# A change to a kernel

A Trainium2 kernel in raw Bass. Each change is traced through the code before it is run; then its result is given, and at the end why.

## The inputs

From the reference program:

~~~python
kernel_name = 'mk_conv_preact_d2_conv_nchw128_3c73a5'
~~~

The reference program's inputs, by name, type and shape:

~~~text
x: float32 [8, 128, 256, 256]
L0_conv_theta_s: float32 [128, 2]
L0_conv_w_dw: float32 [128]
L0_conv_w_pw: float32 [128, 128]
L1_conv_w_c1: float32 [128, 512]
L1_conv_b_c1: float32 [128]
L1_conv_bn1_g: float32 [128]
L1_conv_bn1_b: float32 [128]
L1_conv_dw_w: float32 [128, 1, 3, 3]
L1_conv_dw_b: float32 [128]
L1_conv_gn_g: float32 [128]
L1_conv_gn_b: float32 [128]
L1_conv_pw1_w: float32 [128, 128]
L1_conv_pw1_b: float32 [128]
L1_conv_pw2_w: float32 [128, 128]
L1_conv_pw2_b: float32 [128]
L1_conv_w_c2: float32 [512, 128]
L1_conv_b_c2: float32 [512]
L1_conv_bn2_g: float32 [512]
L1_conv_bn2_b: float32 [512]
~~~

## The kernel

This version passes the check below. Parts that the changes do not touch are left out, as marked.

~~~python
import itertools
from contextlib import ExitStack
import concourse.bass as bass
from concourse import mybir
F32 = mybir.dt.float32
BF16 = mybir.dt.bfloat16
ALU = mybir.AluOpType
ACT = mybir.ActivationFunctionType
P = 128
B, H, W = 8, 256, 256
HH, HW = H // 2, W // 2
G = 4
BANK = 512
ROWS = 8
CH = ROWS * W
NCH = H // ROWS
SLOTS = 4
NG = NCH // SLOTS
HELD = 6
ARENA = 51300
HC = CH // 4
# ... lines 22 to 41 left out
def preact_kernel(nc, x, theta_s, w_dw, w_pwT, w_c1T, b_c1, bn1_g, bn1_b, dw_w, dw_b, gn_g, gn_b,
# ... lines 43 to 45 left out
    with ExitStack() as ctx:
        def sb(name, shape, dt=F32):
            return ctx.enter_context(nc.sbuf_tensor(name, shape, dt))
        def sem(name):
            return ctx.enter_context(nc.semaphore(name))
# ... lines 51 to 101 left out
        v_buf = [cut(CH) for _ in range(2)]
        x1_buf = [cut(CH) for _ in range(SLOTS)]
        ahead = [cut(CH) for _ in range(SLOTS)]
        x1_in = [cut(CH) for _ in range(SLOTS)]
        x1_more = [cut(CH) for _ in range(HELD - SLOTS)]
        squares = cut(CH // 2).bitcast(BF16)
# ... lines 108 to 112 left out
        bands, c1T = (four(x1_buf[0][:, k * (4 * P):(k + 1) * (4 * P)]) for k in range(2))
# ... lines 114 to 130 left out
        y_buf = [cut(CH) for _ in range(SLOTS)]
# ... lines 132 to 169 left out
                return [(tap, 0) for tap in DVE_TAPS if tap not in HEAD_PE_TAPS]
            return [(tap, PE_ROWS if tap == PE_TAP else 0) for tap in DVE_TAPS]
        def early(t):
            return 2 if t < HEAD else EARLY
        def tap_weight(dy, dx):
            return taps[:, 3 * dy + dx:3 * dy + dx + 1]
        def tap_order(s):
            late = [(s - 2, i) for i in range(early(s - 2), len(dve_taps(s - 2)) + 1)]
            soon = [(s - 1, i) for i in range(early(s - 1))]
            pairs = itertools.zip_longest(late, soon)
            return [op for pair in pairs for op in pair if op and 0 <= op[0] < TILES]
        TAP_COUNT = {}
        for s_ in range(TILES + 2):
            for t_, i_ in tap_order(s_):
                TAP_COUNT[t_, i_] = len(TAP_COUNT) + 1
        def o_made(t):
            return TAP_COUNT[t, len(dve_taps(t))]
        def norm_step(s):
            return (s - NT - 2) // NT if s >= NT + 2 and (s - 2) % NT == 0 and s < TILES + NT else None
        def banks(half):
            return ps[:, 2 * half:2 * half + 2, :].rearrange("p a n -> p (a n)")
        def slot(s):
            return ring[:, 1 + s * ROWS:1 + (s + 1) * ROWS, :]
        params_in, late_in = sem("params_in"), sem("late_in")
        passed = sem("passed")
        consts_made = sem("consts_made")
        setup_done = sem("setup_done")
        primed = sem("primed")
        dve_step = sem("dve_step")
        mom_ready, gmom_ready = sem("mom_ready"), sem("gmom_ready")
        var_ready, std_ready = sem("var_ready"), sem("std_ready")
        vec_ready, vec_done = sem("vec_ready"), sem("vec_done")
        shift_ready, c1_ready = sem("shift_ready"), sem("c1_ready")
        bn1_ready, ln_ready, bn2_ready = sem("bn1_ready"), sem("ln_ready"), sem("bn2_ready")
        cov_ready, cov_done = sem("cov_ready"), sem("cov_done")
        slot_in = [sem(f"slot_in{s}") for s in range(SLOTS)]
        ahead_in = [sem(f"ahead_in{s}") for s in range(SLOTS)]
        first_in = [sem(f"first_in{s}") for s in range(SLOTS)]
        x1_loaded = [sem(f"x1_loaded{s}") for s in range(SLOTS)]
        bias0_ready = sem("bias0_ready")
        u_up, v_done, v_left = sem("u_up"), sem("v_done"), sem("v_left")
        top_copied, bottom_copied = sem("top_copied"), sem("bottom_copied")
        dw_acc, warmed = sem("dw_acc"), sem("warmed")
        y_added, y_ready = sem("y_added"), sem("y_ready")
        y1_loaded = [sem(f"y1_loaded{k}") for k in range(2)]
        h2_loaded = [sem(f"h2_loaded{k}") for k in range(2)]
        x_counted, x_added, x_summed = sem("x_counted"), sem("x_added"), sem("x_summed")
        x_in_psum, u_done = sem("x_in_psum"), sem("u_done")
        conv_done, x1_ready, sq_done = sem("conv_done"), sem("x1_ready"), sem("sq_done")
        c1_done, y1_ready, y1_counted = sem("c1_done"), sem("y1_ready"), sem("y1_counted")
        h_ready, dw_put, o_squared = sem("h_ready"), sem("dw_put"), sem("o_squared")
        pool_step, w_ready, product_made = sem("pool_step"), sem("w_ready"), sem("product_made")
        pe_tapped = sem("pe_tapped")
        pw1_done, a_ready, pw2_done, h2_ready = sem("pw1_done"), sem("a_ready"), sem("pw2_done"), sem("h2_ready")
        hT_done, hT_ready = sem("hT_done"), sem("hT_ready")
        gram_done, gram_added = sem("gram_done"), sem("gram_added")
        c2_done, g_ready, s_done = sem("c2_done"), sem("g_ready"), sem("s_done")
        x1_stored = [sem(f"x1_stored{s}") for s in range(SLOTS)]
        y1_stored = [sem(f"y1_stored{k}") for k in range(2)]
        h2_stored = [sem(f"h2_stored{k}") for k in range(4)]
        out_stored = [sem(f"out_stored{s}") for s in range(SLOTS)]
        def nth(t, back=0):
            return t + (1 + LEAD - back)
        def first_chunk(g, s):
# ... lines 234 to 241 stand in the diff
            return isinstance(b, int) and b == B - 1
        CONSTS = 7
        PARAMS = [(theta[:, :], theta_s), (wdw[:, :], w_dw), (c1T[:, :, :], w_c1T), (taps[:, :], dw_w),
                  (c2T[:, :, :], w_c2T), (pwT, w_pwT)]
        LATE_PARAMS = [(bc1[:, :], b_c1), (bn1[:, 0:1], bn1_g), (bn1[:, 1:2], bn1_b), (bdw[:, :], dw_b),
                       (gn[:, 0:1], gn_g), (gn[:, 1:2], gn_b), (pw1T[:, :], pw1_wT), (bpw1[:, :], pw1_b),
                       (pw2T[:, :], pw2_wT), (bpw2[:, :], pw2_b), (bc2[:, :], b_c2), (bn2[:, 0, :], bn2_g),
                       (bn2[:, 1, :], bn2_b)]
        def wait_alone(eng, value, *sems):
            for s_ in sems:
                eng.wait_ge(s_, value)
            eng.sem_inc(passed, 1)
        block = ctx.enter_context(nc.Block())
        @block.sync
        def _(sp):
            def load_x_ahead(b, g, s):
                wait_alone(sp, nth(b * NCH + g * SLOTS + s, SLOTS), x_counted, x_summed)
                sp.dma_start(ahead[s], x[b, :, bass.ds((g * SLOTS + s) * CH, CH)]).then_inc(ahead_in[s], 16)
            def load_ring(b, g, s, first=False):
                t = b * NCH + g * SLOTS + s
                if s == SLOTS - 1 and not first:
                    wait_alone(sp, b * (NG - 1) + g, top_copied)
                wait_alone(sp, nth(t * 2 + 1, 2 * SLOTS), x_in_psum)
                sp.wait_ge(u_done, nth(t, SLOTS if s == SLOTS - 1 else SLOTS - 1))
                sp.dma_start(slot(s), x[b, :, bass.ds((g * SLOTS + s) * CH, CH)]
                             .rearrange("p (r c) -> p r c", c=W)).then_inc(slot_in[s], 16)
            def load_x1(b, j, s):
                n = j * SLOTS + s
                if isinstance(j, int) and n < HELD:
                    return
                if not (isinstance(j, int) and n < HELD + SLOTS):
                    wait_alone(sp, nth(b * NCH + n, SLOTS), c1_done)
                elif final(b):
                    wait_alone(sp, nth(b * NCH + s - SLOTS), c1_done)
                else:
                    wait_alone(sp, nth(b * NCH + s + NCH), sq_done)
                    wait_alone(sp, b * (16 * NG) + (16 * NG + 32), x1_stored[s])
                wait_alone(sp, b * (16 * NG) + (j * SLOTS + s - HELD) // SLOTS * 16 + 32 if isinstance(j, int) else
                           b * (16 * NG) + (j + (s - HELD) // SLOTS) * 16 + 32, x1_stored[(s - HELD) % SLOTS])
                sp.dma_start(x1_in[s], out[b, :, bass.ds((j * SLOTS + (s - HELD)) * CH, CH)]).then_inc(x1_loaded[s], 16)
            def load_image(b, before, tail, following, beyond):
                for s in range(SLOTS):
                    if not (isinstance(b, int) and b == 0):
                        load_ring(b, 0, s, first=True)
                    if before and tail:
                        load_x1(b - 2, NG - 1, s)
                    if following:
                        load_x_ahead(b + 1, 1, s)
                for s in range(SLOTS):
                    load_ring(b, 1, s)
                    if following:
                        load_x_ahead(b + 1, 2, s)
                for s in range(SLOTS):
                    load_ring(b, 2, s)
                    if before:
                        load_x1(b - 1, 1, s)
                    if following:
                        load_x_ahead(b + 1, 3, s)
                for s in range(SLOTS):
                    load_ring(b, 3, s)
                    if before:
                        load_x1(b - 1, 2, s)
                    if following:
                        load_x_ahead(b + 1, 4, s)
                with sp.Fori(4, NG - 1) as g:
                    for s in range(SLOTS):
                        load_ring(b, g, s)
                        if before:
                            load_x1(b - 1, g - 1, s)
                        if following:
                            load_x_ahead(b + 1, g + 1, s)
                for s in range(SLOTS):
                    load_ring(b, NG - 1, s)
                    if before:
                        load_x1(b - 1, NG - 2, s)
                    if beyond:
                        load_x_ahead(b + 2, 0, s)
# ... lines 319 to 326 stand in the diff
                        load_ring(0, g, s)
                        load_x_ahead(1, g + 1, s)
                for s in range(SLOTS):
                    load_ring(0, NG - 1, s)
                    load_x_ahead(2, 0, s)
            for t in range(NCH):
                g, s = t // SLOTS, t % SLOTS
                if g == 0:
                    load_ring(0, 0, s, first=True)
                    continue
                if t == SLOTS:
                    for dst, src in PARAMS:
                        sp.dma_start(dst, src).then_inc(params_in, 16)
                if t == 3 * SLOTS:
                    for dst, src in LATE_PARAMS:
                        sp.dma_start(dst, src).then_inc(late_in, 16)
                chunk, arrived, _ = first_chunk(g, s)
# ... lines 344 to 351 stand in the diff
                load_image(b, before=True, tail=True, following=True, beyond=True)
            load_image(B - 2, before=True, tail=True, following=True, beyond=False)
            load_image(B - 1, before=True, tail=True, following=False, beyond=False)
            for s in range(SLOTS):
                load_x1(B - 2, NG - 1, s)
            for j in range(1, 3):
                for s in range(SLOTS):
                    load_x1(B - 1, j, s)
            with sp.Fori(3, NG) as j:
                for s in range(SLOTS):
                    load_x1(B - 1, j, s)
            for k in range(2):
                sp.wait_ge(y1_stored[k], 16 * (B * NT // 2) + 16)
            sp.wait_ge(bn1_ready, 1)
            for t in range(2):
                sp.dma_start(y1_in[t], y1_dram[t]).then_inc(y1_loaded[t], 16)
            for s in range(TILES + OLD_LAG):
                q, t = s - OLD_LAG, s + 2
                if t < TILES:
                    sp.wait_ge(h_ready, nth(s))
                    sp.dma_start(y1_in[t % 2], y1_dram[t]).then_inc(y1_loaded[t % 2], 16)
                if 0 <= q < TAIL:
                    sp.wait_ge(h2_ready, nth(q))
                    if q >= 4:
                        sp.wait_ge(h2_stored[q % 4], 16 * (q // 4))
                    sp.dma_start(h2_dram[q], o_ring[q % RING]).then_inc(h2_stored[q % 4], 16)
            for k in range(4):
                sp.wait_ge(h2_stored[k], 4 * TAIL)
            sp.wait_ge(bn2_ready, 1)
            def load_output_group(g):
                for k in range(2):
                    sp.wait_ge(c2_done, nth(g * SLOTS + (NCH - SLOTS + 2 * k + 1)))
                    sp.dma_start(h2_in[k], h2_dram[g * 2 + k]).then_inc(h2_loaded[k], 16)
            for k in range(2):
                sp.dma_start(h2_in[k], h2_dram[k]).then_inc(h2_loaded[k], 16)
            with sp.Fori(1, (B - 1) * NG) as g:
                load_output_group(g)
            for s in range(SLOTS):
                sp.wait_ge(out_stored[s], 16 * (B * NG))
        @block.gpsimd
        def _(pool):
# ... lines 393 to 446 left out
            def store_image(b, n):
                with pool.Fori(0, NG) as g:
                    for s in range(SLOTS):
                        pool.wait_ge(y_ready, n * NCH + g * SLOTS + (s + 1))
                        pool.dma_start(out[b, :, bass.ds((g * SLOTS + s) * CH, CH)], y_buf[s],
# ... lines 452 to 454 left out
                store_image(b, b + 1)
        @block.scalar
        def _(act):
            for stored in x1_stored + y1_stored:
                act.sem_inc(stored, 16)
            for counter in (x_summed, x_added, x_in_psum, x1_ready, sq_done, y1_ready, y1_counted, h_ready, dw_put,
                            a_ready, hT_ready, o_squared, g_ready):
                act.sem_inc(counter, LEAD)
            def square_root(n):
                act.wait_ge(var_ready, n)
                nc.scalar.activation(std, var, ACT.Sqrt).then_inc(std_ready, 1)
            def put_x(b, g, s, half):
                n = (b * NCH + g * SLOTS + s) * 2 + half
                if half == 0:
                    act.wait_ge(slot_in[s], b * (16 * NG) + g * 16 + 16)
                act.wait_ge(x1_ready, nth(n, 2))
                nc.scalar.activation(banks(half), ring[:, bass.ds(1 + s * ROWS + half * 4, 4), :]
                                     .rearrange("p r c -> p (r c)"), ACT.Copy).then_inc(x_in_psum, 1)
            def put_next(b, g, s, half, last):
                if s < SLOTS - 1:
                    put_x(b, g, s + 1, half)
                elif not last:
                    put_x(b, g + 1, 0, half)
            def x1_made(s, place):
                if place == "held" and s >= 2 * SLOTS - HELD:
                    return x1_more[s - (2 * SLOTS - HELD)]
                return x1_in[s] if place == "first" else x1_buf[s]
            def take_x1(b, g, s, half, place):
                t = b * NCH + g * SLOTS + s
                first = place == "first"
                act.wait_ge(conv_done, nth(t * 2 + half))
                if half == 0:
                    act.wait_ge(x1_stored[s], b * (16 * NG) + g * 16 + 16)
                    act.wait_ge(sq_done, nth(t, SLOTS))
                    if first and not (isinstance(b, int) and b < 2):
# ... lines 490 to 495 stand in the diff
                        act.wait_ge(bias0_ready, b + 1)
                total = sums_first[:, half, s:s + 1] if first else sums_x1[:, half, bass.ds(g * SLOTS + s, 1)]
                nc.scalar.activation(x1_made(s, place)[:, half * (CH // 2):(half + 1) * (CH // 2)], banks(half),
                                     ACT.Identity, bias=bias0, accum_out=total).then_inc(x1_ready, 1)
            def store_x1(b, g, s, place):
                i = g * SLOTS + s
                act.wait_ge(x1_ready, nth((b * NCH + i) * 2 + 1))
                act.dma_start(out[b, :, bass.ds(i * CH, CH)], x1_made(s, place)).then_inc(x1_stored[s], 16)
            def square_x1(b, g, s, place, c):
                i = g * SLOTS + s
                t = b * NCH + i
                act.wait_ge(sq_done, nth(t, 1))
                if c is not None:
                    act.wait_ge(y1_counted, nth(c))
                total = sums_first[:, 2, s:s + 1] if place == "first" else sums_x1[:, 2, bass.ds(i, 1)]
# ... lines 511 to 518 stand in the diff
                i = g * SLOTS + s
                kept = isinstance(b, int) and b == 0 and g == 0
                out_ = squares[:, 0:BANK] if kept else piece
                nc.scalar.activation(out_, piece, ACT.Identity,
                                     accum_out=sums_x[:, 0, bass.ds(i, 1)]).then_inc(x_added, 1)
                wait_alone(act, nth(q), x_added)
                nc.scalar.activation(out_, piece, ACT.Square,
                                     accum_out=sums_x[:, 1, bass.ds(i, 1)]).then_inc(x_summed, 1)
            def make_y1(b, g, s):
                c = b * NCH + g * SLOTS + s
                k, half = s // 2, s % 2
                act.wait_ge(c1_done, nth(c))
                if half == 0:
                    act.wait_ge(y1_stored[k], b * (16 * NG) + g * 16 + 16)
                    act.wait_ge(y1_counted, nth(c, SLOTS - 1))
                nc.scalar.activation(y1_out[k][:, half * HC:(half + 1) * HC], ps[:, 4 + half, :],
                                     ACT.Identity, bias=bias1,
                                     accum_out=sums_y1[:, 0, bass.ds(c, 1)]).then_inc(y1_ready, 1)
                if half == 1:
                    act.wait_ge(y1_ready, nth(c))
                    ahead_by = (g * SLOTS + s) // 2 if isinstance(g, int) else g * 2 + k
                    if isinstance(g, int) and g * SLOTS + s < SLOTS:
                        tile = b * NT + (NT - 2 + ahead_by)
                    elif isinstance(g, int) and g * SLOTS + s < HELD:
                        tile = b * NT + (NT - HELD // 2 - 2 + ahead_by)
                    else:
                        tile = b * NT + (ahead_by - HELD // 2)
                    act.dma_start(y1_dram[tile], y1_out[k]).then_inc(y1_stored[k], 16)
            def square_y1(b, g, s, beside=None):
                c = b * NCH + g * SLOTS + s
                act.wait_ge(y1_ready, nth(c))
                if beside is not None:
                    act.wait_ge(sq_done, nth(beside, 1))
                act.wait_ge(y1_counted, nth(c, 1))
                nc.scalar.activation(y1_squares, y1_out[s // 2][:, (s % 2) * HC:(s % 2 + 1) * HC], ACT.Square,
                                     accum_out=sums_y1[:, 1, bass.ds(c, 1)]).then_inc(y1_counted, 1)
            def shift_group(b, g, before, tail, ahead_of, place):
                first, last = place == "first", place == "last"
                for s in range(SLOTS):
                    chunk = None
                    if before:
                        if s == SLOTS - 1:
                            chunk = (b - 1, g, 0)
                        elif not first:
                            chunk = (b - 1, g - 1, s + 1)
                        elif tail:
                            chunk = (b - 2, NG - 1, s + 1)
                    if chunk:
                        make_y1(*chunk)
                    if first and s == 1 and before:
                        square_root(b * 2 + 1)
# ... lines 570 to 576 stand in the diff
                    put_next(b, g, s, 0, last and final(b))
                    if last and s == 1 and not final(b):
                        square_root(b * 2 + 2)
                    take_x1(b, g, s, 1, place)
                    store_x1(b, g, s, place)
# ... lines 582 to 592 stand in the diff
                    shift_group(b, g, before, tail, (b + 1, g + 1) if following else None, "")
                shift_group(b, NG - 2, before, tail, (b + 1, NG - 1) if following else None, "held")
                shift_group(b, NG - 1, before, tail, (b + 2, 0) if beyond else None, "last")
            for t in range(NCH):
                sum_x(0, t // SLOTS, t % SLOTS)
            square_root(1)
            act.wait_ge(primed, 1)
            for half in range(2):
                put_x(0, 0, 0, half)
            image(0, before=False, tail=False, following=True, beyond=True)
            image(1, before=True, tail=False, following=True, beyond=True)
            with act.Fori(2, B - 2) as b:
                image(b, before=True, tail=True, following=True, beyond=True)
            image(B - 2, before=True, tail=True, following=True, beyond=False)
            image(B - 1, before=True, tail=True, following=False, beyond=False)
            for s in range(1, SLOTS):
                make_y1(B - 2, NG - 1, s)
                square_y1(B - 2, NG - 1, s)
            square_root(2 * B)
            act.wait_ge(c1_ready, B)
            for s in range(SLOTS):
                make_y1(B - 1, 0, s)
                square_y1(B - 1, 0, s)
            for s in range(SLOTS):
                make_y1(B - 1, 1, s)
                square_y1(B - 1, 1, s)
            with act.Fori(2, NG) as g:
                for s in range(SLOTS):
                    make_y1(B - 1, g, s)
                    square_y1(B - 1, g, s)
            square_root(2 * B + 1)
            act.wait_ge(bn1_ready, 1)
            def make_h(t):
                p = t % RING
                if t >= RING:
# ... lines 628 to 724 left out
        def _(pe):
# ... lines 726 to 734 left out
            def conv(b, g, s):
                t = b * NCH + g * SLOTS + s
                k = s % 2
                for half in range(2):
# ... lines 739 to 741 left out
                    for r in range(2 * half, 2 * half + 2) if not three_in_v(b, s) else ():
# ... lines 743 to 750 left out
            def c1(b, g, s):
                c = b * NCH + g * SLOTS + s
                n = g * SLOTS + s
                held = isinstance(g, int) and n < HELD
                if held:
                    i = NCH - SLOTS + n if n < SLOTS else NCH - HELD - SLOTS + n
                    pe.wait_ge(x1_ready, nth((b * NCH + i) * 2 + 1))
                    block = x1_buf[n] if n < SLOTS else x1_more[n - SLOTS]
# ... lines 759 to 770 left out
            def shift_group(b, g, before, tail, place):
                first, last = place == "first", place == "last"
                for s in range(SLOTS):
                    conv(b, g, s)
                    if before and first and s == 0:
                        channel_means(b * 2 + 1, group_mean)
                    if last and s == 0 and not final(b):
                        channel_means(b * 2 + 2, group_mean, ps_small_x)
                    if last and s == 2 and not final(b):
                        vector_product(b * 2 + 2, pwT[:, :], q0, ps_small_x)
                    if before:
                        if s >= 2:
                            if first and s == 2:
                                pe.wait_ge(c1_ready, b)
                            c1(b - 1, g, s - 2)
                        elif not first:
                            c1(b - 1, g - 1, s + 2)
                        elif tail:
                            c1(b - 2, NG - 1, s + 2)
                    if before and first and s == 1:
                        vector_product(b * 2 + 1, c1T_ll, q1)
            def image(b, before, tail):
                pe.wait_ge(shift_ready, b + 1)
                shift_group(b, 0, before, tail, "first")
                shift_group(b, 1, before, tail, "second")
                with pe.Fori(2, NG - 1) as g:
                    shift_group(b, g, before, tail, "")
                shift_group(b, NG - 1, before, tail, "last")
            pe.wait_ge(setup_done, 1)
# ... lines 800 to 821 left out
            def first_conv(q):
# ... lines 823 to 826 left out
                elif q == TAIL + 1:
# ... lines 828 to 928 left out
        def _(dve):
            stt, ts, tt = nc.vector.scalar_tensor_tensor, nc.vector.tensor_scalar, nc.vector.tensor_tensor
            for counter in (x_counted, u_done, h2_ready, s_done):
# ... lines 932 to 946 left out
                ts(var, tmp, EPS, None, ALU.add).then_inc(var_ready, 1)
                dve.wait_ge(std_ready, n)
                refine(rstd, std, var)
            dve.wait_ge(params_in, 16 * len(PARAMS))
            dve.wait_ge(consts_made, CONSTS)
            start_steps(0)
            for axis, center, inverse, before, after in ((0, center_y, inv_center_y, up, down),
                                                         (1, center_x, center_w, left, right)):
                th = theta[:, axis:axis + 1]
                done(ts(tmp, th, -1.0, None, ALU.mult))
                done(tt(center, th, tmp, ALU.max))
                done(ts(center, center, -1.0, 1.0, ALU.mult, ALU.add))
                done(ts(center, center, TINY, None, ALU.max))
                done(nc.vector.reciprocal(inverse, center))
                done(ts(before, th, 0.0, None, ALU.max))
                done(tt(before, before, inverse, ALU.mult))
                done(ts(after, tmp, 0.0, None, ALU.max))
                done(tt(after, after, inverse, ALU.mult))
            done(tt(center_w, center_y, center_x, ALU.mult))
            done(tt(center_w, center_w, wdw[:, :], ALU.mult))
            ll, lh, hl, hh = (c1T[:, q, :] for q in range(4))
            nc.vector.tensor_copy(c1T_ll, ll)
            tt(bands[:, 0, :], ll, lh, ALU.add)
            tt(bands[:, 1, :], ll, lh, ALU.subtract)
            tt(bands[:, 2, :], hl, hh, ALU.add)
            done(tt(bands[:, 3, :], hl, hh, ALU.subtract))
            tt(c1H[:, 0, :], bands[:, 0, :], bands[:, 2, :], ALU.add)
            tt(c1H[:, 1, :], bands[:, 0, :], bands[:, 2, :], ALU.subtract)
            tt(c1H[:, 2, :], bands[:, 1, :], bands[:, 3, :], ALU.add)
            done(tt(c1H[:, 3, :], bands[:, 1, :], bands[:, 3, :], ALU.subtract))
            done(ts(c1H[:, :, :], c1H[:, :, :], 0.5, None, ALU.mult))
            for n, tap in enumerate(HEAD_PE_TAPS):
                ts(tap_diag[:, n, :], ident[:, :], tap_weight(*tap), None, ALU.mult)
            nc.vector.memset(gram[:, :], 0.0).then_inc(setup_done, 1)
            dve.wait_ge(setup_done, 1)
# ... lines 982 to 989 stand in the diff
                for r in pieces:
                    last = nc.vector.bn_stats(stats_x[:, bass.ds(i * (6 * DVE_PIECES) + 6 * r, 6)],
                                              chunk[:, r * BANK:(r + 1) * BANK])
                if DVE_PIECES - 1 in pieces:
                    last.then_inc(x_counted, 1)
            def pad_row(row):
                return ts(ring[:, row, :], ones[:, 0:1].broadcast_to([P, W]), pad_x, None, ALU.mult)
            def pad_columns(k):
                for col in (0, W + 1):
                    last = ts(u_buf[k][:, :, col], ones[:, 0:ROWS], pad_u, None, ALU.mult)
                return last
            def x_moments(b, n):
                wait_alone(dve, nth(b * NCH + (NCH - 1)), x_counted, x_summed)
                nc.vector.tensor_reduce(part[:, :], sums_x[:, :, :], mybir.AxisListType.X, ALU.add)
                done(nc.vector.bn_aggr(mom, stats_x[:, :]))
                ts(part[:, :], part[:, :], 1.0 / (H * W), None, ALU.mult)
                done(stt(out=mom[:, 1:2], in0=mom[:, 0:1], scalar=mom[:, 0:1], in1=mom[:, 1:2],
                         op0=ALU.mult, op1=ALU.add))
                stt(out=mom, in0=mom, scalar=DVE_PIECES / 4, in1=part[:, :],
                    op0=ALU.mult, op1=ALU.add).then_inc(mom_ready, 1)
            def group_variance(n, gm, ps_means):
                dve.wait_ge(gmom_ready, n)
                done(nc.vector.tensor_copy(gm, ps_means[:, 0:2]))
                done(stt(out=tmp, in0=gm[:, 0:1], scalar=gm[:, 0:1], in1=gm[:, 1:2],
                         op0=ALU.mult, op1=ALU.subtract))
                done(ts(tmp, tmp, 0.0, -1.0, ALU.min, ALU.mult))
                ts(var, tmp, EPS, None, ALU.add).then_inc(var_ready, 1)
            def group_root(n):
                dve.wait_ge(std_ready, n)
                refine(rstd, std, var)
            def x_scales(n):
                group_root(n)
                ts(pad_x, gmom_x[:, 0:1], 1.0, None, ALU.mult)
                done(tt(scale0, center_w, rstd, ALU.mult))
                done(tt(scale0r, scale0, right, ALU.mult))
# ... lines 1025 to 1037 left out
                dve.wait_ge(x1_ready, nth((b * NCH + (NCH - 1)) * 2 + 1))
                dve.wait_ge(sq_done, nth(b * NCH + (NCH - 1)))
                nc.vector.tensor_reduce(mom[:, 0:1], sums_x1[:, 0:2, :].rearrange("p a n -> p (a n)"),
                                        mybir.AxisListType.X, ALU.add)
                done(nc.vector.tensor_reduce(mom[:, 1:2], sums_x1[:, 2, :], mybir.AxisListType.X, ALU.add))
                ts(mom, mom, 1.0 / (H * W), None, ALU.mult).then_inc(mom_ready, 1)
            def x1_scales(n):
                group_root(n)
                tt(q1, rstd, gmom[:, 0:1], ALU.mult).then_inc(vec_ready, 1)
            def c1_weights(b, n):
                dve.wait_ge(c1_done, nth(b * NCH, 1))
                ts(w_c1b[:, :, :], c1H[:, :, :], rstd, None, ALU.mult)
                dve.wait_ge(vec_done, n)
                dve.wait_ge(y1_ready, nth(b * NCH, 1))
                stt(out=bias1, in0=ps_small[:, 4:5], scalar=-2.0, in1=bc1[:, :],
                    op0=ALU.mult, op1=ALU.add).then_inc(c1_ready, 1)
            def shift_rows(b, g, s, before, tail, ahead_of, place):
                t = b * NCH + g * SLOTS + s
                k = s % 2
                first, last = place == "first", place == "last"
                nx, n1 = b * 2 + 2, b * 2 + 1
                for near in range(s, min(s + 2, SLOTS)):
                    dve.wait_ge(slot_in[near], b * (16 * NG) + g * 16 + 16)
                if s == 0 and not first:
                    dve.wait_ge(top_copied, b * (NG - 1) + g)
                dve.wait_ge(conv_done, nth(t * 2 + 1, 4))
                if first and s == 0:
                    pad_columns(0)
                    done(pad_row(0))
                if first and s == 1:
                    done(pad_columns(1))
                    if not (isinstance(b, int) and b == 0):
                        x_weights()
                if last and s == 0:
                    done(pad_row(SLOTS * ROWS + 1))
                u = u_buf[k][:, :, 1:W + 1]
# ... lines 1074 to 1079 stand in the diff
                if first and s == 2 and before:
# ... lines 1081 to 1087 stand in the diff
                    dve.wait_ge(bottom_copied, b * (NG - 1) + (g + 1))
                stt(out=u, in0=ring[:, s * ROWS + 2:(s + 1) * ROWS + 2, :], scalar=down, in1=u,
                    op0=ALU.mult, op1=ALU.add).then_inc(u_done, 1)
                if first and s == 1 and before:
# ... lines 1092 to 1098 stand in the diff
                left_added = stt(out=v, in0=u_buf[k][:, :, 0:W], scalar=left, in1=u, op0=ALU.mult, op1=ALU.add)
                if three_in_v(b, s):
                    left_added.then_inc(v_left, 1)
                    if ahead_of and not late:
                        count_x(*ahead_of, s, range(2, DVE_PIECES))
                    dve.wait_ge(v_left, g * 2 + ((B - 2) * NG + s // 2 + 1) if final(b) else b * NG + (g + (1 - NG)))
                    stt(out=v, in0=u_buf[k][:, :, 2:W + 2], scalar=right, in1=v,
                        op0=ALU.mult, op1=ALU.add).then_inc(v_done, 1)
                else:
                    left_added.then_inc(v_done, 1)
                if late and not final(b):
                    x_moments(b + 1, nx)
                if ahead_of and late:
                    count_x(*ahead_of, s)
                if last and s == 2 and not final(b):
                    x_scales(nx)
                if first and s == 2 and before:
                    x1_scales(n1)
# ... lines 1117 to 1128 stand in the diff
                for s in range(SLOTS):
                    shift_rows(b, NG - 1, s, before, tail, (b + 2, 0) if beyond else None, "last")
            for t in range(NCH):
                count_x(0, t // SLOTS, t % SLOTS)
            start_steps(SETUP_STEPS)
            x_moments(0, 1)
            group_variance(1, gmom_x, ps_small_x)
            x_scales(1)
            dve.wait_ge(late_in, 16 * len(LATE_PARAMS))
            x_weights()
            IMAGE_STEPS = 27
            image(0, before=False, tail=False, following=True, beyond=True)
            start = SETUP_STEPS + steps[1]
            start_steps(start)
            image(1, before=True, tail=False, following=True, beyond=True)
            assert steps[1] == IMAGE_STEPS, steps[1]
            with dve.Fori(2, B - 2) as b:
                start_steps((b - 1) * IMAGE_STEPS + start)
                image(b, before=True, tail=True, following=True, beyond=True)
            assert steps[1] == IMAGE_STEPS, steps[1]
            start_steps((B - 3) * IMAGE_STEPS + start)
            image(B - 2, before=True, tail=True, following=True, beyond=False)
            image(B - 1, before=True, tail=True, following=False, beyond=False)
            x1_moments(B - 1)
            group_variance(2 * B, gmom, ps_small)
            x1_scales(2 * B)
            c1_weights(B - 1, 2 * B)
            dve.wait_ge(y1_ready, nth(B * NCH, 1))
            dve.wait_ge(y1_counted, nth(B * NCH, 1))
            done(nc.vector.tensor_reduce(part[:, :], sums_y1[:, :, :], mybir.AxisListType.X, ALU.add))
            done(ts(mom, part[:, :], 1.0 / (B * HH * HW), None, ALU.mult))
            done(stt(out=tmp, in0=mom[:, 0:1], scalar=mom[:, 0:1], in1=mom[:, 1:2],
                     op0=ALU.mult, op1=ALU.subtract))
            done(ts(tmp, tmp, 0.0, -1.0, ALU.min, ALU.mult))
            root(2 * B + 1)
# ... lines 1164 to 1261 left out
            count = float(B * HH * HW)
            dve.wait_ge(gram_added, B)
            ts(h2_mean, gram[:, P:P + 1], 1.0 / count, None, ALU.mult).then_inc(cov_ready, 1)
# ... lines 1265 to 1268 left out
            stt(out=gram[:, 0:P], in0=gram[:, 0:P], scalar=1.0 / count, in1=ps[:, 1, 0:P],
# ... lines 1270 to 1284 left out
            def join_bands(g, s):
# ... lines 1286 to 1292 left out
                if not isinstance(g, int):
                    dve.wait_ge(out_stored[s], g * 16)
                pairs = y_buf[s].rearrange("p (n e) -> p n e", e=2)
                low, high = (s_buf[k][:, n].rearrange("p r a c -> p (r a c)") for n in range(2))
                tt(pairs[:, :, 0], low, high, ALU.add)
                tt(pairs[:, :, 1], low, high, ALU.subtract).then_inc(y_added, 1)
# ... lines 1299 to 1344 left out
~~~

## The check

Each version is built for the chip and then run in the instruction-level simulator with its race detector on. The run must end, and the outputs must be finite and agree with the reference within bounds. A version can fail by a data race, a semaphore race, a deadlock, NaN or inf, wrong values, a read of memory that it has not written, or a refusal by the build. The simulator fills memory that was never written with NaN and refuses most reads of bytes that still belong to an earlier tile. The race detector takes semaphore waits and drains, with what follows from them, as order. Queue order serves between TensorE's matmuls and transposes, except in the row-tile case below; on another engine it does not order a compute instruction's write after an earlier compute instruction's read, whatever the distance. It also counts as data races, when nothing orders them, two engines on one PSUM bank and 32-partition quadrant, reads included; two matmuls from different row tiles of one tiling mode into one bank and quadrant; and two Pool instructions in which different Q7 cores both read or both write the same 16 partitions, the cores being counted from each operand's start partition. A wait on an engine's compute instruction covers its earlier compute instructions. Most reads of SBUF or PSUM bytes last written under another tensor's name are refused, padding included.

## Change 1, to the kernel above

~~~diff
--- before.py
+++ after.py
@@ -234,8 +234,14 @@
             if g == 0:
                 return slot(s).rearrange("p r c -> p (r c)"), slot_in[s], 16
             return (ahead[s], ahead_in[s], g * 8 + 8) if g % 2 else (x1_in[s], first_in[s], g * 8)
-        def ahead_count(b, g):
-            return b * (16 * NG) + g * 16 + (16 - 16 * (NG // 2))
+        def counted_chunk(b, g, s):
+            if isinstance(b, int) and b == 0:
+                return first_chunk(g, s)
+            if isinstance(b, int) and b == 1 and isinstance(g, int) and g == 0:
+                return x1_buf[s], first_in[s], 8 * NG
+            return ahead[s], ahead_in[s], b * (16 * NG) + g * 16 - 8 * NG
+        def first_pairs(s):
+            return [divmod(n, SLOTS) for n in (2 * s, 2 * s + 1)]
         def three_in_v(b, s):
             return not (isinstance(b, int) and b == 0) and (s % 2 == 1 if final(b) else s == SLOTS - 1)
         def final(b):
@@ -319,8 +325,6 @@
             def load_first_image():
                 for s in range(SLOTS):
                     load_ring(0, 1, s)
-                    load_x_ahead(1, 1, s)
-                for s in range(SLOTS):
                     load_x_ahead(1, 2, s)
                 with sp.Fori(2, NG - 1) as g:
                     for s in range(SLOTS):
@@ -344,8 +348,12 @@
                 if g > 2:
                     wait_alone(sp, nth(t, 2 * SLOTS), x_counted, x_summed)
                 sp.dma_start(chunk, x[0, :, t * CH:(t + 1) * CH]).then_inc(arrived, 16)
+            sp.wait_ge(setup_done, 1)
             for s in range(SLOTS):
-                load_x_ahead(1, 0, s)
+                sp.dma_start(x1_buf[s], x[1, :, s * CH:(s + 1) * CH]).then_inc(first_in[s], 16)
+            for s in range(SLOTS):
+                wait_alone(sp, nth(NCH - SLOTS + s), x_counted, x_summed)
+                sp.dma_start(ahead[s], x[1, :, (SLOTS + s) * CH:(SLOTS + s + 1) * CH]).then_inc(ahead_in[s], 16)
             load_first_image()
             load_image(1, before=True, tail=False, following=True, beyond=True)
             with sp.Fori(2, B - 2) as b:
@@ -490,6 +498,9 @@
                         act.wait_ge(c1_done, nth(b * NCH + s, NCH + SLOTS))
                     if place == "second" and not (isinstance(b, int) and b == 0):
                         act.wait_ge(c1_done, nth(b * NCH + s, NCH))
+                    if place == "second" and isinstance(b, int) and b == 0:
+                        act.wait_ge(x_counted, nth(NCH + s))
+                        act.wait_ge(x_summed, nth(NCH + s))
                     if place == "held" and s >= 2 * SLOTS - HELD and not (isinstance(b, int) and b == 0):
                         act.wait_ge(c1_done, nth(b * NCH + s, NCH + SLOTS - HELD))
                     if first and s == 0:
@@ -511,8 +522,7 @@
                 nc.scalar.activation(squares, x1_made(s, place), ACT.Square, accum_out=total).then_inc(sq_done, 1)
             def sum_x(b, g, s):
                 q = b * NCH + g * SLOTS + s
-                chunk, arrived, count = first_chunk(g, s) if isinstance(b, int) and b == 0 else \
-                    (ahead[s], ahead_in[s], ahead_count(b, g))
+                chunk, arrived, count = counted_chunk(b, g, s)
                 act.wait_ge(arrived, count)
                 wait_alone(act, nth(q, 1), x_summed)
                 piece = chunk[:, DVE_PIECES * BANK:]
@@ -570,7 +580,11 @@
                     if ahead_of:
                         if last and s == 0:
                             act.wait_ge(mom_ready, b * 2 + 2)
-                        sum_x(*ahead_of, s)
+                        if first and isinstance(b, int) and b == 0:
+                            for pair in first_pairs(s):
+                                sum_x(1, *pair)
+                        else:
+                            sum_x(*ahead_of, s)
                     if chunk:
                         square_y1(*chunk, beside=b * NCH + g * SLOTS + s)
                     take_x1(b, g, s, 0, place)
@@ -582,11 +596,7 @@
                     put_next(b, g, s, 1, last and final(b))
                     square_x1(b, g, s, place, chunk and chunk[0] * NCH + chunk[1] * SLOTS + chunk[2])
             def image(b, before, tail, following, beyond):
-                first_image = isinstance(b, int) and b == 0
-                shift_group(b, 0, before, tail, (b + 1, 0 if first_image else 1) if following else None, "first")
-                if first_image:
-                    for s in range(SLOTS):
-                        sum_x(1, 1, s)
+                shift_group(b, 0, before, tail, (b + 1, 1) if following else None, "first")
                 shift_group(b, 1, before, tail, (b + 1, 2) if following else None, "second")
                 shift_group(b, 2, before, tail, (b + 1, 3) if following else None, "")
                 with act.Fori(3, NG - 2) as g:
@@ -982,8 +992,7 @@
             SETUP_STEPS = 23
             assert steps[1] == SETUP_STEPS
             def count_x(b, g, s, pieces=range(DVE_PIECES)):
-                chunk, arrived, count = first_chunk(g, s) if isinstance(b, int) and b == 0 else \
-                    (ahead[s], ahead_in[s], ahead_count(b, g))
+                chunk, arrived, count = counted_chunk(b, g, s)
                 if 0 in pieces:
                     dve.wait_ge(arrived, count)
                 i = g * SLOTS + s
@@ -1074,6 +1083,7 @@
                 stt(out=u, in0=ring[:, s * ROWS:(s + 1) * ROWS, :], scalar=up, in1=slot(s),
                     op0=ALU.mult, op1=ALU.add).then_inc(u_up, 1)
                 late = last and s == 0
+                pairs = first_pairs(s) if first and isinstance(b, int) and b == 0 else None
                 if first and s == 1:
                     dve.wait_ge(x1_ready, nth(b * (2 * NCH), 1))
                     x_bias(1 if isinstance(b, int) and b == 0 else b * 2)
@@ -1081,7 +1091,9 @@
                     group_variance(n1, gmom, ps_small)
                 if last and s == 2 and not final(b):
                     group_variance(nx, gmom_x, ps_small_x)
-                if ahead_of and not late:
+                if pairs:
+                    count_x(1, *pairs[0])
+                elif ahead_of and not late:
                     count_x(*ahead_of, s, range(0, 2))
                 dve.wait_ge(u_up, t + 1)
                 if s == SLOTS - 1 and not last:
@@ -1092,7 +1104,9 @@
                     x1_moments(b - 1)
                 if late:
                     keep_first(b)
-                if ahead_of and not late and not three_in_v(b, s):
+                if pairs:
+                    count_x(1, *pairs[1])
+                elif ahead_of and not late and not three_in_v(b, s):
                     count_x(*ahead_of, s, range(2, DVE_PIECES))
                 dve.wait_ge(u_done, nth(t))
                 v = v_buf[k].rearrange("p (r c) -> p r c", c=W)
@@ -1117,12 +1131,8 @@
                 if first and s == 3 and before:
                     c1_weights(b - 1, n1)
             def image(b, before, tail, following, beyond):
-                first_image = isinstance(b, int) and b == 0
-                for s in range(SLOTS):
-                    shift_rows(b, 0, s, before, tail, (b + 1, 0 if first_image else 1) if following else None, "first")
-                if first_image:
-                    for s in range(SLOTS):
-                        count_x(1, 1, s)
+                for s in range(SLOTS):
+                    shift_rows(b, 0, s, before, tail, (b + 1, 1) if following else None, "first")
                 with dve.Fori(1, NG - 1) as g:
                     for s in range(SLOTS):
                         shift_rows(b, g, s, before, tail, (b + 1, g + 1) if following else None, "")
~~~

### Trace

1. The hunks in order.
 - Helpers: `ahead_count` goes. `counted_chunk(b, g, s)` and `first_pairs(s)` come in.
 - Sync, first image: `load_x_ahead(1, 1, s)` goes, and `load_x_ahead(1, 2, s)` follows each `load_ring(0, 1, s)`.
 - Sync, before `load_first_image()`: a wait on `setup_done`, four loads into `x1_buf[s]` on `first_in[s]`, then four loads of group 1 into `ahead[s]` on `ahead_in[s]`.
 - Scalar `take_x1`: waits on `x_counted` and `x_summed` for "second" of image 0.
 - Scalar `sum_x`, `shift_group`, `image`: two chunks of image 1 per step of group 0.
 - Vector `count_x`, `shift_rows`, `image`: the same on DVE.

2. Are the `ahead_in` values right? In the prologue, odd groups use `ahead[s]` with count g*8+8: g=1 gives 16, g=3 gives 32, g=5 gives 48, g=7 gives 64. With NCH=32, SLOTS=4 and NG=8 there are four loads, so 64 in all. The old formula for b=1, g=0 was 128+0+(16-64)=80. The new formula for b=1, g=1 is 128+16-64=80, the fifth load. For g=2 it gives 96, the sixth. For b=1, g=7 it gives 176. For b=2, g=0 it gives 256-64=192, the next load. The dropped load shifts every later value by 16, which matches.

3. Are the `first_in` values right? Even prologue groups from 2 use `x1_in[s]` with g*8: 16, 32, 48 for g=2, 4, 6. The new load is the fourth, and 8*NG=64 is the wait. Earlier loads on this semaphore are known complete because sum and count of chunk 24+s needed 48. Is the new load issued before the g=6 load completes, so that two in flight fill one count? Sync issues g=6 and g=7 after waiting on nth(t, 8). After g=7 it waits only for `setup_done`. On DVE, `setup_done` is incremented in setup, before `count_x(0, ...)` starts. So `sp.wait_ge(setup_done, 1)` does not say that chunk 24+s has been consumed or has landed.

4. Can a waiter on `first_in[s]` >= 48 be met by the new load? The g=6 load into `x1_in[s]` brings 32 to 48. The new load into `x1_buf[s]` brings 48 to 64. Sync issues chunks 24..27, then 28..31, each of these after a wait. Chunk 28's wait is nth(28, 8), meaning chunk 20 is done. Chunk 31's wait covers chunk 23. Nothing there covers chunk 24..27. Then `dma_start(x1_buf[0], ...).then_inc(first_in[0], 16)` follows at once.

5. Is chunk 24's DMA ordered before that increment by anything? The wait value for chunk t=24 is nth(24, 8). `LEAD` is left out, but nth(t)=t+1+LEAD means chunk t done, so nth(24, 8) means chunk 16 done. The reader of chunk 24 on Scalar and Vector waits `first_in[0]` >= 48. At the time of issue of the new load, `x_counted` and `x_summed` need only have reached chunk 23. Chunk 24's count may be pending, its DMA in flight.

6. Two DMAs then share one semaphore with no order between them. The Trainium skill's DMA page states that a DMA increments in parts by up to 16 engines, that completion is not FIFO per issuing engine, and that with two in flight on one semaphore the count of the first can be filled by the second. So a wait for 48 could be met by 32 plus sixteen increments mixed from both loads.

7. Does the passing code contain the same pattern on these semaphores? Within the prologue, g=4 on `first_in[s]` is issued at t=16+s after nth(t, 8), chunk 8+s done, which is the g=2 load on the same slot; its waiters passed. g=6 waits for 16+s. Likewise g=5 on `ahead_in` waits for chunk 12+s, the g=3 load. Each issue follows its predecessor's consumption. For g=2 there is no predecessor on `first_in`. The g=3 loads (t=12+s) wait for chunk 4+s, again the g=1 load on `ahead_in`. `slot_in[s]` at b=0, g=1 has waits on `x_in_psum` and `u_done`. The new `ahead` loads keep the pattern: nth(28+s). Only the new `x1_buf` loads break it.

8. Could the `setup_done` wait be late enough? Vector executes setup after `params_in`, then the counts. The order in program text is: memset with `setup_done`, `dve.wait_ge(setup_done, 1)`, `SETUP_STEPS`, then much later `for t in range(NCH): count_x(0, ...)`. Setup therefore precedes even chunk 0's count on Vector. Since sync has already waited for `x_counted` to reach chunk 23 at t=31, the `setup_done` wait is already satisfied and adds no time. Its purpose is the `x1_buf[0]` region, which `bands` and `c1T` alias.

9. Would a later wait in sync's stream help? The four `x1_buf` loads come before the `wait_alone(sp, nth(NCH - SLOTS + s), ...)` lines. Those cover chunk 28+s and come too late. No Scalar or Vector increment lies between.

10. How close in time is it? At chunk 31's issue chunk 23 is just done, and chunk 24's load was issued when chunk 16 finished, eight chunks earlier. It has likely landed in fact, so values would probably be right. A detector judging order rather than timing sees a wait for 48 on `first_in[s]` with increments of the fourth load not ordered after it.

11. Is the order given through chunk 24's waiter by another path? The wait for `first_in[0]` >= 48 executes on Vector in `count_x(0, 6, 0)`, after chunk 23's `bn_stats` increments. Sync's knowledge stops at chunk 23's completion. For s=0 the waiter comes right after chunk 23 on Vector, and nothing proves it passed. For s=3, the waiter is chunk 27's, further off.

12. Remaining places. `x1_buf[s]` bytes: `bands` and `c1T` are read in setup, ended by the memset carrying `setup_done`, after `done(...)` steps; the name for `x1_buf` is whatever `cut` yields from one arena. The tap loop's `ts` into `tap_diag` reads `taps`, not those. `take_x1` "second" at image 0 writes `x1_buf[s]` after nth(32+s) on both counters, covering readers of chunk (1,0,s). "held" and later also write after this.

13. Deadlock check: Scalar at group 0 sums chunks 2s and 2s+1 of image 1, in q order 32..39, and Vector counts the same order. `take_x1` second s=0 needs count 32, made in group 0. `load_x_ahead(1, 2, s)` waits nth(40+s, 4), chunk 36+s, made at steps s=2 and 3 of group 0, after sync's `load_ring(0, 1, s)`. `load_ring(0, 1, 0)` is issued first; `load_ring(0, 1, 1)` stands behind chunk 36, reached at step s=2 of group 0. Group 0's own slots are already loaded, and `put_next` into slot (1,0) needs only `load_ring(0,1,0)`. No cycle appears.

14. `square_x1` and `keep_first`: `sums_x` columns for i=0..7 of image 1 are written after `x_moments(0, 1)` read them; Scalar's first write follows `bias0_ready` or `x1_ready` chains as before, through `square_root(1)`, which needs `var_ready`. This closes.

15. Ranking: the unordered increment of `first_in[s]` against the pending wait for 48 is visible on every schedule to an order-based check, and is met in the prologue, before any other new access. The remaining places close. The forecast is a semaphore race on `first_in[0]`.

Verdict before the run: it fails with a semaphore race (chance of passing: 15 in 100).

### Result

The version failed with a semaphore race.

~~~text
SemaphoreRace: Activation (I-4963) waits for semaphore $128 first_in0 >= 48, which can be met by SP (I-146) (incremented it to 48) and also by SP (I-176) (incremented it to 64): on hardware the wait may pass after either.
~~~

## Trying a fix

Step 5 found it. `Activation (I-4963)` is the reader of chunk 24, waiting for `first_in0 >= 48`; `SP (I-146)` is its group 6 load. `SP (I-176)` is the new `x1_buf[0]` load, reaching 64. Each new load needs chunk 24+s summed and counted first.

~~~diff
--- before.py
+++ after.py
@@ -351,4 +351,5 @@
             sp.wait_ge(setup_done, 1)
             for s in range(SLOTS):
+                wait_alone(sp, nth(NCH - 2 * SLOTS + s), x_counted, x_summed)
                 sp.dma_start(x1_buf[s], x[1, :, s * CH:(s + 1) * CH]).then_inc(first_in[s], 16)
             for s in range(SLOTS):
~~~

Both readers of chunk 24+s pass their wait for 48 before raising `x_counted` and `x_summed`, so all four increments to 64 now follow them. Chunks 24 to 31 are already issued, so no cycle arises, and no space is added. What remains is a hidden fault: another alias of `x1_buf` in left-out lines, or an access in image 0 that the race masked. The printed paths close, which favours a pass. Chance of passing: 82 in 100.

The patched version passed the check.

The run confirms that the added wait removes the reported race, and the check found no second fault behind it; the patched version was not run on a chip. It cures the fault, because the new increments now follow both readers' waits. "Each new load needs chunk 24+s summed and counted first" is stricter than the rule: a wait by sync for `first_in[s]` to reach 48 before the new load would also do, and so would a semaphore of the load's own. Given up is issuing these loads while chunks 24 to 27 are still being consumed.

## Why change 1 failed

An increment that a wait does not count is safe when ordered after that wait, or after the increments it counts. Before the change, `wait_alone(sp, nth(t, 2 * SLOTS), x_counted, x_summed)` gave each prologue load from group 3 on that order, and image 1's group 0 used `ahead_in[s]`, behind chunk 28+s.

The Trainium skill's DMA page gives the reason and reports stale partitions on trn2, so a chip is exposed as well. No stale read was shown here; a mix-up is unlikely but not excluded.

The trace in hindsight. The forecast was right. Steps 4 to 6 decided it.

Step 3 is false where it says "Earlier loads on this semaphore are known complete". At that point sync knows only of chunks up to 23; steps 4 and 5 correct this.

Step 14 is false in "Scalar's first write follows `bias0_ready`": the first `sum_x(1, ...)` stands before `take_x1`, which holds that wait. The `var_ready` wait in `square_root(1)` is what orders it, so its conclusion holds.

Step 10 miscounts where it says "eight chunks earlier": from chunk 16 to chunk 23 is seven chunks. The forecast does not rest on it.

Steps 5 and 12 touched left-out lines, `LEAD` and the `cut` layout. The patched version keeps the new aliasing, the group pairing and the change's own waits, which settles the doubts of steps 12 and 13 for the simulator only.

To carry over. When a load is added to a semaphore that already serves earlier loads, check that the new load is ordered after the previous load's full count on that same semaphore, or after every wait for that count, for instance through a wait on its consumers; a wait from which neither follows, such as one for an earlier chunk, does not make the new increment safe.
